# A change to a kernel

A Trainium2 kernel in raw Bass. Each change is traced through the code before it is run; then its result is given, and at the end why.

## The inputs

From the reference program:

~~~python
kernel_name = 'mk_decoder_postln_d1_seqx_r2_44c2c3'
~~~

The reference program's inputs, by name, type and shape:

~~~text
x: float32 [2, 1024, 512]
ctx_1024: float32 [2, 2048, 512]
L0_attn_Wq: float32 [512, 512]
L0_attn_bq: float32 [512]
L0_attn_Wk: float32 [512, 512]
L0_attn_bk: float32 [512]
L0_attn_Wv: float32 [512, 512]
L0_attn_bv: float32 [512]
L0_attn_Wo: float32 [512, 512]
L0_attn_bo: float32 [512]
L0_xattn_wq: float32 [512, 512]
L0_xattn_wk: float32 [512, 512]
L0_xattn_wv: float32 [512, 512]
L0_xattn_wo: float32 [512, 512]
L0_xattn_bo: float32 [512]
L0_ffn_router_w: float32 [512, 8]
L0_ffn_router_b: float32 [8]
L0_ffn_w1: float32 [8, 512, 1024]
L0_ffn_b1: float32 [8, 1024]
L0_ffn_w2: float32 [8, 1024, 512]
L0_ffn_b2: float32 [8, 512]
~~~

## The kernel

This version passes the check below. Parts that the changes do not touch are left out, as marked.

~~~python
import itertools
import numpy as np
from contextlib import ExitStack
import concourse.bass as bass
from concourse import mybir
F32 = mybir.dt.float32
F32R = mybir.dt.float32r
I32 = mybir.dt.int32
U32 = mybir.dt.uint32
ALU = mybir.AluOpType
ACT = mybir.ActivationFunctionType
AX = mybir.AxisListType
P = 128
B, T, M, D = 2, 1024, 2048, 512
# ... lines 15 to 17 left out
NC = D // P
NT = T // P
NTOK = B * T
MT = M // P
HALF = 512
NH = T // HALF
HT = NT // NH
MCH = M // HALF
E, F, TOPK = 8, 1024, 2
NF = F // P
CAP = -(-5 * NTOK * TOPK // (4 * E))
NS = CAP // P
SLOTS = E * CAP
COLS = E * NS
FAR = 8192
SCALE = float(DH) ** -0.5
EPS = 1e-5
STK = 3 * DH
SHIFT = 2
RSQRT_MAGIC = 0x5F3759DF
# ... lines 38 to 51 left out
EO = 3
TILES_Y = 2
FOUR = 4
PARTS = 3
PIECES_Y = B * NT // TILES_Y
HALF_Y = B * NT // 2
class Semaphore:
    def __init__(self, sem):
        self.sem, self.value = sem, 0
class Signal:
    def __init__(self, on, by=1):
        self.on, self.sem, self.by, self.at = on, on.sem, by, {}
    def expect(self, key):
        self.on.value += self.by
        self.at[key] = self.on.value
    def __getitem__(self, key):
        return self.sem, self.at[key if isinstance(key, tuple) else (key,)]
    def now(self):
        return self.sem, self.on.value
# ... lines 71 to 73 left out
    def wait_ge(self, sem, value):
        if self.seen.get(id(sem), 0) < value:
            self.seen[id(sem)] = value
            self.engine.wait_ge(sem, value)
class Steps:
    def __init__(self, engine, sem):
        self.engine, self.sem, self.value = engine, sem, 0
    def settle(self, instruction):
        instruction.then_inc(self.sem, 1)
        self.value += 1
        self.engine.wait_ge(self.sem, self.value)
class Shelf:
    def __init__(self, nc, at):
        self.nc, self.at = nc, at
    def __call__(self, name, shape, dt=F32):
        tensor = self.nc.alloc_sbuf_tensor_at(name, shape, dt, offset=self.at)
        size = 4 * int(np.prod(shape[1:]))
        self.at += -(-size // 32) * 32
        assert self.at <= self.nc.sbuf_top, name
        return tensor
def program(nc, t):
    ctx = ExitStack()
    with ctx:
        def signal(name, by=1):
            return Signal(Semaphore(ctx.enter_context(nc.semaphore(name))), by)
        def signals(name, n, by=1):
            return [signal(f"{name}{i}", by) for i in range(n)]
        def signals_on(name, n):
            on = Semaphore(ctx.enter_context(nc.semaphore(name)))
            return [Signal(on) for _ in range(n)]
# ... lines 104 to 112 left out
        y_rows = nc.dram_tensor("y_rows", (NTOK + P, D), F32).ap()
        x1_logit_parts = nc.dram_tensor("x1_logit_parts", (B, NH, P, HALF), F32).ap()
        pairs = [ctx.enter_context(nc.psum_tensor(f"banks{2 * i}", [P, 2, HALF], F32)) for i in range(4)]
        def bank(i):
            return pairs[i // 2][:, i % 2, :]
# ... lines 118 to 136 left out
        TAIL_BYTES = 50624
        tail_base = (nc.sbuf_top - TAIL_BYTES) // 32 * 32
        loop_base = -(-nc.sbuf_base // 32) * 32
        put = Shelf(nc, loop_base)
# ... lines 141 to 145 left out
        context_base = put.at
# ... lines 147 to 149 left out
        put = Shelf(nc, tail_base)
# ... lines 151 to 166 left out
        before = put("before", [P, HT + 1, E])
# ... lines 168 to 171 left out
        table = put("table", [P, 2, COLS])
        tok, tok_f = put("tok", [P, COLS], U32), put("tok_f", [P, COLS])
        log_parts = Shelf(nc, log_parts_at)("log_parts", [P, HALF])
        put = Shelf(nc, context_base)
# ... lines 176 to 180 left out
        put = Shelf(nc, loop_base)
# ... lines 182 to 205 left out
        put.at = context_base - 4 * P - 2 * 4 * HALF
        pre = [put(f"pre{i}", [P, HALF]) for i in range(2)]
        assert put.at <= context_base
        put = Shelf(nc, q_t_at)
# ... lines 210 to 212 left out
        put = Shelf(nc, loop_base)
        w_parts["xq"] = [put("wxq_hi", [P, NC, D], F32R), Shelf(nc, wxq_at)("wxq_lo", [P, NC, D], F32R)]
        w_raw["xq"] = wxq
        x1_parts = [put("x1_t_hi", [P, NC, HALF], F32R), Shelf(nc, x1_t_at)("x1_t_lo", [P, NC, HALF], F32R)]
        put = Shelf(nc, loop_base)
        w1_raw, w1_hi = put("w1_raw", [P, NC, F]), put("w1_hi", [P, NC, F], F32R)
        w2_raw = put("w2_raw", [P, NF, D])
# ... lines 220 to 226 stand in the diff
        b1c = put("b1c", [P, E, NF])
        assert put.at <= tail_base
        put = Shelf(nc, tail_base)
        hid_lo = put("hid_lo", [P, NF, CAP], F32R)
# ... lines 231 to 240 stand in the diff
        turns = [(n, h) for n in range(NG) for h in range(NH)] + \
                [(n, h) for h in range(NH) for n in range(NG, B * NG)]
        turn_of = {key: turn for turn, key in enumerate(turns)}
        stays = [n for i, (n, _) in enumerate(turns) if not i or turns[i - 1][0] != n]
        stay_of = list(itertools.accumulate(int(i > 0 and turns[i - 1][0] != n) for i, (n, _) in enumerate(turns)))
# ... lines 246 to 301 left out
        counts_zero, router_ready, folded = signals_on("fold_done", 3)
        fold_in = signal("fold_in", 2 * 16)
        folds_summed, folds_turned = signals_on("folds_summed", 2)
        fold_copied, parts_copied = signals_on("parts_copied", 2)
# ... lines 306 to 309 left out
        logits_done, logits_shifted, chosen_ready, before_ready, ranks_taken, hot_ready, table_added = \
            signals_on("routing_done", 7)
        x2_out = signals("x2_out", NH, 32)
        w1_in, w2_in, b2_in = signal("w1_in", 16), signal("w2_in", 16), signals("b2_in", 2, 16)
        b1_in = signal("b1_in", 16)
        tok_ready = signal("tok_ready")
        xg_in = signals("xg_in", NS, 16)
        xe_turned, xe_split_hi, xe_split = signal("xe_turned"), signal("xe_split_hi"), signal("xe_split")
        w1_split_hi, w2_split_hi = signals_on("experts_hi", 2)
# ... lines 319 to 325 stand in the diff
        final_act, final_dve = signal("final_act"), signal("final_dve")
        out_done = signals("out_done", 2, 16)
        dve_step, pool_step = (ctx.enter_context(nc.semaphore(n)) for n in ("dve_step", "pool_step"))
        signals_of = {
# ... lines 330 to 396 left out
            "fetch_b2": lambda e: (b2_in[e % 2],),
            "tokens": lambda: (tok_ready,),
            "gather": lambda e, i: (xg_in[i],),
            "turn_xe": lambda e, i: (xe_turned, xe_split_hi, xe_split),
            "split_w1": lambda e, c: (w1_split_hi, w1_split),
# ... lines 402 to 407 stand in the diff
            "final_act": lambda q: (final_act, out_done[0]),
            "final_dve": lambda q: (final_dve, out_done[1]),
        }
        emptied_by = {
            "keys": keys_biased, "values": values_done, "queries": queries_above, "kv": kv_added,
# ... lines 413 to 419 stand in the diff
        plan = []
        bank_of, held_before, holder = {}, {}, {}
        part_slot, part_before, part_last = {}, {}, [None, None]
        gates = {}
        def do(stage, *key, ring=None):
            unit = (stage, *key)
            if ring is not None:
                take_bank(unit, ring.next())
            if stage in SHARED:
                s = len(part_slot) % 2
                part_slot[unit], part_before[unit], part_last[s] = s, part_last[s], unit
            plan.append(unit)
            for x in signals_of[stage](*key) if stage in signals_of else ():
                x.expect(unit if stage in SHARED and x in (part_hi, part_lo, *part_out) else key)
# ... lines 434 to 701 left out
        def denominators(until):
            while pending and pending[0][0] <= until:
                _, t, s = pending.pop(0)
# ... lines 705 to 734 left out
        for _ in linear_attention_sums(0):
# ... lines 736 to 793 left out
        for turn, (n, h) in enumerate(turns):
# ... lines 795 to 899 left out
        up_ring, xe_ring, down_ring = Ring(0, 2), Ring(4, 5), Ring(6, 7)
        def gather(e, i):
# ... lines 902 to 909 left out
        for i in range(NS):
            gather(0, i)
        for i in range(NS):
            turn_xe(0, i)
# ... lines 914 to 925 stand in the diff
                gather(e + 2, i)
                do("down", e, i, ring=down_ring)
# ... lines 928 to 943 stand in the diff
                                                             (left[0][:, c], right[1][:, c]),
                                                             (left[1][:, c], right[0][:, c]))]
        def columns(parts, cols):
            return [part[:, :, cols] for part in parts]
# ... lines 948 to 960 left out
        def weight_free(name):
            last = B * NH - 1
            return {"ck": keys_summed, "cv": values_summed}[name][last, HT - 1]
# ... lines 964 to 967 left out
        def keys_of(t):
            return k_stack[stay_of[t] % 2]
# ... lines 970 to 978 stand in the diff
        block = ctx.enter_context(nc.Block())
        @block.tensor
        def _(_eng):
            pe = Waits(nc.tensor)
            def free_bank(*unit):
                if held_before[unit]:
                    pe.wait_ge(*emptied(held_before[unit]))
                return bank(bank_of[unit])
# ... lines 987 to 1078 left out
            def fold_turn():
# ... lines 1080 to 1183 left out
            def parts(b, h):
                for g in range(NG):
                    pe.wait_ge(*divided[turn_of[b * NG + g, h], HT - 1])
                pe.wait_ge(*folded[()])
                by_column_groups(bank(bank_of["parts", b, h]),
                                 [(head_w[:, g, :], heads_t[:, g, h * HALF:(h + 1) * HALF]) for g in range(NG)],
                                 start=False).then_inc(parts_summed.sem, 1)
            def logits(b, h):
                out = free_bank("logits", b, h)
                pe.wait_ge(*parts_copied[b, h])
# ... lines 1194 to 1196 left out
            def ranks(b, h):
# ... lines 1198 to 1212 left out
            def turn_xe(e, i):
                out = free_bank("turn_xe", e, i)
                pe.wait_ge(*xg_in[i][e, i])
                transpose_tile(out, xg[i]).then_inc(xe_turned.sem, 1)
            def up(e, f):
                first = bank_of["up", e, f] // 2
                free_bank("up", e, f)
                if f == 0:
                    pe.wait_ge(*w1_split[e, NC - 1])
                    pe.wait_ge(*xe_split[e, NS - 1])
                terms = [(w[:, c, tile_of(f)], x[:, c]) for c in range(NC)
                         for w, x in ((w1_hi, xe_hi), (w1_hi, xe_lo), (w1_lo, xe_hi))]
                for n, (w, x) in enumerate(terms):
                    for h in range(2):
# ... lines 1227 to 1234 stand in the diff
                    pe.wait_ge(*hid_split[e, f])
                    done = accumulate(out, [(a[:, f, tile_of(i)], w[:, f, :])
                                            for a, w in ((hid_hi, w2_hi), (hid_hi, w2_lo), (hid_lo, w2_hi))],
                                      start=f == 0, stop=f == NF - 1)
                done.then_inc(down_summed.sem, 1)
            here = {"keys": keys, "values": values, "queries": queries, "kv": kv_sums, "heads": heads,
                    "turn_heads": turn_heads, "project": project, "turn_x1": turn_x1, "xq": xq,
                    "ctx_k_first": ctx_k_first, "ctx_k": ctx_k, "ctx_v_first": ctx_v_first, "ctx_v": ctx_v,
                    "max": max_scores, "shift": shift, "score": score, "num": numerators, "den": denominators_of,
# ... lines 1244 to 1250 stand in the diff
        @block.vector
        def _(_eng):
            dve, V = Waits(nc.vector), nc.vector
            step = Steps(dve, dve_step)
            def pass_gate(name):
                for at in gates[name]:
                    dve.wait_ge(*at)
# ... lines 1258 to 1295 left out
            def queries(m, g):
# ... lines 1297 to 1300 left out
                V.tensor_scalar(low[s][:, :], bank(bank_of["queries", m, g]), bq_col[:, g:g + 1], 0.0,
                                ALU.add, ALU.min).then_inc(queries_below.sem, 1)
# ... lines 1303 to 1348 left out
            def project(b, n):
                row = x_nat[n // HT][:, n % HT, :]
# ... lines 1351 to 1355 left out
            def root_step(a, b, y):
                step.settle(V.tensor_tensor(b, y, y, ALU.mult))
                step.settle(V.tensor_tensor(b, b, a, ALU.mult))
                step.settle(V.scalar_tensor_tensor(y, b, 1.5, y, ALU.add, ALU.mult))
# ... lines 1360 to 1422 left out
            def fold_turn():
# ... lines 1424 to 1429 left out
            def rows(b, h, k, part):
                row = y_nat[:, k, :]
# ... lines 1432 to 1458 left out
            def logits(b, h):
# ... lines 1460 to 1462 left out
                V.tensor_tensor(lg[:, :, :], bank(bank_of["logits", b, h])[:, 0:HT * E]
                                .rearrange("p (n e) -> p n e", n=HT), sv[:, :, :], ALU.subtract) \
# ... lines 1465 to 1505 left out
            def ranks(b, h):
# ... lines 1507 to 1536 left out
                V.tensor_tensor(table[:, :, :], bank(bank_of["table", b, h])[:, 0:2 * COLS]
                                .rearrange("p (w c) -> p w c", w=2), table[:, :, :], ALU.add) \
                    .then_inc(table_added.sem, 1)
            def tokens():
                dve.wait_ge(*table_added[B - 1, NH - 1])
# ... lines 1542 to 1544 left out
                V.tensor_copy(tok[:, :], tok_f[:, :]).then_inc(tok_ready.sem, 1)
            def turn_xe(e, i):
                dve.wait_ge(*xe_split_hi[e, i])
                V.tensor_tensor(xe_lo[:, :, tile_of(i)],
                                bank(bank_of["turn_xe", e, i]).rearrange("p (c n) -> p c n", c=NC),
                                xe_hi[:, :, tile_of(i)].bitcast(F32), ALU.subtract).then_inc(xe_split.sem, 1)
            def split_w1(e, c):
                dve.wait_ge(*w1_split_hi[e, c])
                V.tensor_tensor(w1_lo[:, c, :], w1_raw[:, c, :], w1_hi[:, c, :].bitcast(F32), ALU.subtract) \
                    .then_inc(w1_split.sem, 1)
            def split_w2(e, f):
                dve.wait_ge(*w2_split_hi[e, f])
                V.tensor_tensor(w2_lo[:, f:f + 2, :], w2_raw[:, f:f + 2, :], w2_hi[:, f:f + 2, :].bitcast(F32),
                                ALU.subtract).then_inc(w2_split.sem, 1)
            def up(e, f):
# ... lines 1560 to 1562 left out
            def down(e, i):
                out = eo[(e * NS + i) % EO]
                turn = e * NS + i
                dve.wait_ge(*down_summed[e, i])
                dve.wait_ge(*b2_in[e % 2][e])
                if turn >= EO:
                    dve.wait_ge(*y_added[down_order[turn - EO]])
                V.tensor_tensor(out[:, :], bank(bank_of["down", e, i]), b2s[e % 2][:, :], ALU.add) \
                    .then_inc(eo_biased.sem, 1)
# ... lines 1572 to 1582 stand in the diff
                if q % (PIECES_Y // 2) == PIECES_Y // 2 - 1:
                    step.settle(done)
                    cols = slice((q + 1) * TILES_Y - HALF_Y, (q + 1) * TILES_Y)
                    a, y = root_a[:, cols], root_y[:, cols].bitcast(I32)
                    step.settle(V.tensor_scalar(a, mean_var_y[:, cols, 1], EPS, None, ALU.add))
                    step.settle(V.tensor_scalar(y, a.bitcast(I32), 1, None, ALU.logical_shift_right))
                    done = V.tensor_scalar(y, y, -1.0, float(RSQRT_MAGIC), ALU.mult, ALU.add)
                done.then_inc(final_stats.sem, 1)
# ... lines 1591 to 1597 stand in the diff
                    "fill_ones": fill_ones, "split_chunk": split_chunk, "split_weight": split_weight, "keys": keys,
                    "values": values, "queries": queries, "kv": kv_sums, "mask_kv": mask_kv, "heads": heads,
                    "turn_heads": turn_heads, "project": project, "norm1": norm1, "turn_x1": turn_x1, "max": take_max, "shift_high": shift_high,
                    "xq": lambda *key: split_part("xq", *key), "ctx_k": lambda *key: split_part("ctx_k", *key),
                    "add_pair": add_pair, "invert": invert, "zero_counts": zero_counts, "rows": rows,
                    "row_root": row_root, "row_shift": row_shift, "fold": fold, "fold_turn": fold_turn, "logits": logits,
# ... lines 1604 to 1610 stand in the diff
        @block.scalar
        def _(_eng):
            act, S = Waits(nc.scalar), nc.scalar
            def pass_gate(name):
                for at in gates[name]:
                    act.wait_ge(*at)
            def split_chunk(m, c):
# ... lines 1618 to 1620 left out
                S.activation(src_parts[m % 2][0][:, c, :], raw[m % 2][:, c, :], ACT.Copy).then_inc(chunk_hi.sem, 1)
            def split_weight(name, c):
# ... lines 1623 to 1625 left out
                if name == "xq":
                    act.wait_ge(*queries_summed[B * NH - 1, NG - 1])
                S.activation(w_parts[name][0][:, c, :], w_raw[name][:, c, :], ACT.Copy).then_inc(weight_hi.sem, 1)
            def keys(m, n):
                s = n % 2
                act.wait_ge(*keys_below[m, n])
                S.activation(low[s][:, :], low[s][:, :], ACT.Exp).then_inc(keys_exp.sem, 1)
# ... lines 1633 to 1639 left out
            def turn_heads(b, n):
                act.wait_ge(*att_turned[b, n])
                if b or n:
                    act.wait_ge(*projected[b, n - 1] if n else projected[b - 1, NT - 1])
                S.activation(att_t[0][:, :, :].rearrange("p g n -> p (g n)"), bank(bank_of["turn_heads", b, n]), ACT.Copy) \
                    .then_inc(att_t_hi.sem, 1)
            def turn_x1(b, h, k):
# ... lines 1647 to 1649 left out
                if b:
                    act.wait_ge(*queries_summed[B * NH - 1, NG - 1])
# ... lines 1652 to 1655 left out
            def split_part(summed, unit):
# ... lines 1657 to 1660 left out
                S.activation(out_parts[s][0][:, :], bank(bank_of[unit]), ACT.Copy).then_inc(part_hi.sem, 1)
            def xq(b, h, g):
                split_part(xq_summed[b, h, g], ("xq", b, h, g))
            def x1_logits(b, h):
# ... lines 1665 to 1669 left out
                S.activation(out_parts[s][0][:, :].bitcast(F32), bank(bank_of[unit]), ACT.Identity,
                             bias=first_lane[:, 0:1]).then_inc(part_hi.sem, 1)
# ... lines 1672 to 1710 left out
            def copy_num(t):
# ... lines 1712 to 1714 left out
                S.activation(num_c[t % 2][:, :], bank(NUM), ACT.Copy).then_inc(num_copied.sem, 1)
            def copy_den(t):
# ... lines 1717 to 1719 left out
                S.activation(den_c[:, :], bank(DEN), ACT.Copy).then_inc(den_copied.sem, 1)
            def x2(b, h, k):
                row = y_nat[:, k, :]
# ... lines 1723 to 1726 left out
            def fold():
                act.wait_ge(*folds_summed[()])
                S.activation(log_parts[:, :], bank(bank_of["fold",]), ACT.Copy).then_inc(fold_copied.sem, 1)
            def parts(b, h):
                act.wait_ge(*parts_summed[b, h])
                S.activation(log_parts[:, :], bank(bank_of["parts", b, h]), ACT.Copy).then_inc(parts_copied.sem, 1)
            def route_exp(b, h):
                act.wait_ge(*logits_shifted[b, h])
                S.activation(ex8[:, :, :], sv[:, :, :], ACT.Exp).then_inc(router_exp.sem, 1)
            def turn_xe(e, i):
                act.wait_ge(*xe_turned[e, i])
                if e:
                    act.wait_ge(*up_summed[e - 1, NF - 1])
# ... lines 1740 to 1742 left out
            def split_w1(e, c):
                act.wait_ge(*w1_in[e])
                if e:
                    act.wait_ge(*up_summed[e - 1, NF - 1])
                S.activation(w1_hi[:, c, :], w1_raw[:, c, :], ACT.Copy).then_inc(w1_split_hi.sem, 1)
            def split_w2(e, f):
                act.wait_ge(*w2_in[e])
                if e:
                    act.wait_ge(*down_summed[e - 1, NS - 1])
                S.activation(w2_hi[:, f:f + 2, :], w2_raw[:, f:f + 2, :], ACT.Copy).then_inc(w2_split_hi.sem, 1)
            def up(e, f):
                first = bank_of["up", e, f] // 2
                act.wait_ge(*up_summed[e, f])
                act.wait_ge(*b1_in[()])
                if e or f >= 2:
                    act.wait_ge(*hid_split[e, f - 2] if f >= 2 else hid_split[e - 1, NF - 2 + f])
                S.activation(hid[f % 2][:, :].rearrange("p (h n) -> p h n", h=2), pairs[first][:, :, 0:HC],
                             ACT.Gelu, bias=b1c[:, e, f:f + 1]).then_inc(hid_done.sem, 1)
                act.wait_ge(*hid_done[e, f])
                if e:
                    act.wait_ge(*down_summed[e - 1, NS - 1])
                S.activation(hid_hi[:, f, :], hid[f % 2][:, :], ACT.Copy).then_inc(hid_split_hi.sem, 1)
# ... lines 1765 to 1775 stand in the diff
                    "shift_high": shift_high, "shift": shift, "score": score, "copy_num": copy_num, "copy_den": copy_den, "x2": x2,
                    "x1_logits": x1_logits, "fold": fold, "parts": parts, "route_exp": route_exp, "turn_xe": turn_xe,
                    "split_w1": split_w1,
                    "split_w2": split_w2, "up": up, "final_act": final_act_rows}
# ... lines 1780 to 1782 left out
            act.wait_ge(*out_done[0].now())
        @block.gpsimd
        def _(_eng):
            pool, G = Waits(nc.gpsimd), nc.gpsimd
            def load_consts():
                for tile, src in ((identity, t["identity"]), (same_head, t["same_head"]), (head_of, t["head_of"]),
# ... lines 1789 to 1792 left out
                    G.dma_start(tile[:, :], src).then_inc(const_in.sem, 16)
                G.dma_start(router_bias[:, :], t["L0_ffn_router_b"].partition_broadcast(P)).then_inc(const_in.sem, 16)
                G.dma_start(router_pad[:, :, :], t["router_pad"].rearrange("(c p) e -> p c e", p=P)) \
                    .then_inc(const_in.sem, 16)
                G.dma_start(x2_rows[NTOK:, :], t["zeros"]).then_inc(scratch_init.sem, 16)
                G.dma_start(y_rows[NTOK:, :], t["zeros"]).then_inc(scratch_init.sem, 16)
            def pass_gate(name):
                for at in gates[name]:
                    pool.wait_ge(*at)
# ... lines 1802 to 1807 left out
            def add_head(t, s, j):
# ... lines 1809 to 1811 left out
                G.tensor_tensor(a[:, j, :], a[:, j, :], b[:, j, :], ALU.add).then_inc(pair_added.sem, 1)
# ... lines 1813 to 1827 left out
            def divide(t, k):
# ... lines 1829 to 1834 left out
                G.tensor_tensor(heads_t[:, g, h * HALF + k * P:h * HALF + (k + 1) * P],
                                num_c[t % 2][:, tile_of(k)], den_c[:, tile_of(k)], ALU.mult).then_inc(divided.sem, 1)
            def gather(e, i):
                pool.wait_ge(*scratch_init[()])
                pool.wait_ge(*tok_ready[()])
                for x in x2_out:
                    pool.wait_ge(*x.now())
                if e:
                    pool.wait_ge(*xe_turned[e - 1, i])
                turn = e * NS + i
                G.indirect_dma_start(out=xg[i][:, :], out_offset=None, in_=x2_rows,
                                     in_offset=bass.IndirectOffsetOnAxis(ap=tok[:, turn:turn + 1], axis=0)) \
                    .then_inc(xg_in[i].sem, 16)
            def down(e, i):
                turn = e * NS + i
                pool.wait_ge(*eo_ready[e, i])
                if turn:
                    pool.wait_ge(*y_added[down_order[turn - 1]])
# ... lines 1853 to 1858 stand in the diff
                step.settle(G.tensor_tensor(b, b, a, ALU.mult))
                step.settle(G.tensor_scalar(b, b, 1.5, None, ALU.add))
                step.settle(G.tensor_tensor(y, b, y, ALU.mult))
            def final_roots(half):
                cols = slice(half * HALF_Y, (half + 1) * HALF_Y)
                a, b, y = root_a[:, cols], root_b[:, cols], root_y[:, cols]
                pool.wait_ge(*final_stats[(half + 1) * PIECES_Y // 2 - 1])
                step.settle(G.tensor_scalar(a, a, -0.5, None, ALU.mult))
                for _ in range(3):
                    root_step(a, b, y)
                step.settle(G.tensor_tensor(b, mean_var_y[:, cols, 0], y, ALU.mult))
                G.tensor_scalar(neg_shift_y[:, cols], b, -1.0, None, ALU.mult).then_inc(final_root.sem, 1)
            here = {"gate_loop": pass_gate, "gate_second": pass_gate, "gate_experts": pass_gate, "gate_tail": pass_gate,
# ... lines 1872 to 1881 stand in the diff
            def pass_gate(name):
                for at in gates[name]:
                    sp.wait_ge(*at)
            def load_first(c):
                rows_of_chunk = tile_of(c)
                Q.dma_start(raw[0][:, c, :], chunks[0][rows_of_chunk, :]).then_inc(x_first[c].sem, 16)
                Q.dma_start(w_raw["k"][:, c, :], t["wk_t"][rows_of_chunk, :]).then_inc(wk_first[c].sem, 16)
            def load_values(c):
                Q.dma_start(w_raw["v"][:, c, :], t["wv_t"][tile_of(c), :]).then_inc(wv_first[c].sem, 16)
            def load_bias(n):
                if n == "q":
                    Q.dma_start(bq_col[:, :], t["bq_cols"]).then_inc(bias_in[n].sem, 16)
                else:
                    row = t["L0_xattn_bo"] if n == "xo" else t[f"L0_attn_b{n}"]
                    Q.dma_start(bias_rows[n][:, :], row.partition_broadcast(P)).then_inc(bias_in[n].sem, 16)
            def load_weight(name):
                src, tile = {"q": ("wq_t", w_raw["q"]), "o": ("wo_t", wo),
                             "xq": ("xwq_t", wxq), "ck": ("xwk_t", w_raw["ck"]), "cv": ("xwv_t", w_raw["cv"])}[name]
                if name in ("ck", "cv"):
                    sp.wait_ge(*kv_summed[B * NH - 1, NG - 1])
                Q.dma_start(tile[:, :, :], t[src].rearrange("(c p) n -> p c n", p=P)).then_inc(w_in[name].sem, 16)
            def load_chunk(m):
                if m == 1:
                    sp.wait_ge(*weight_lo["k", NC - 1])
                else:
                    sp.wait_ge(*chunk_lo[m - 2, NC - 1])
                Q.dma_start(raw[m % 2][:, :, :], chunks[m].rearrange("(c p) n -> p c n", p=P)) \
                    .then_inc(chunk_in[m % 2].sem, 16)
            def store_ones():
                sp.wait_ge(*ones_set[()])
# ... lines 1912 to 1914 left out
            def fetch_x(b, h):
                if b:
                    sp.wait_ge(*x1_out[h][b - 1, h])
                    sp.wait_ge(*x1_turned[b - 1, h, HT - 1])
                else:
                    sp.wait_ge(*weight_lo["q" if h else "v", NC - 1])
                Q.dma_start(x_nat[h][:, :, :], t["x"][b][h * HALF:(h + 1) * HALF, :]
                            .rearrange("(n p) d -> p n d", p=P)).then_inc(x_in[h].sem, 16)
            def store_x1(b, h):
                first = b * T + h * HALF
                sp.wait_ge(*x1_biased[b, h])
                Q.dma_start(x1_rows[first:first + HALF, :].rearrange("(n p) d -> p n d", p=P), x_nat[h][:, :, :]) \
                    .then_inc(x1_out[h].sem, 16)
            def store_parts(unit, dest):
                s = part_slot[unit]
                sp.wait_ge(*part_lo[unit])
                for part, tile in enumerate(out_parts[s]):
                    Q.dma_start(dest[part], tile[:, :].bitcast(F32)).then_inc(part_out[s].sem, 16)
# ... lines 1933 to 1976 left out
            def load_shift(t):
                sp.wait_ge(*shift_copied[t])
                sp.wait_ge(*max_taken[t, MCH - 1, HT - 1, HG - 1])
# ... lines 1980 to 1984 left out
            def load_fold():
                Q.dma_start(y_nat[:, :, :], t["xwo"].rearrange("(c p) n -> p c n", p=P)).then_inc(fold_in.sem, 16)
                Q.dma_start(bxo_cols[:, :], t["bxo_cols"]).then_inc(fold_in.sem, 16)
            def load_xwo():
                Q.dma_start(xwo[:, :, :], t["xwo_t"].rearrange("(c p) n -> p c n", p=P)).then_inc(xwo_in.sem, 16)
                for tile, src in ((earlier, t["earlier"]), (lane_no, t["lane_no"]), (col_no, t["col_no"])):
                    Q.dma_start(tile[:, :], src).then_inc(xwo_in.sem, 16)
            def fetch_parts(b, h):
                if b or h:
                    sp.wait_ge(*table_summed[(b, h - 1) if h else (b - 1, NH - 1)])
                else:
                    sp.wait_ge(*folds_turned[()])
                Q.dma_start(log_parts[:, :], x1_logit_parts[b, h]).then_inc(parts_in.sem, 16)
            def fetch_rows(b, h):
                if h:
                    sp.wait_ge(*x2_out[h - 1][b, h - 1])
                elif b:
                    sp.wait_ge(*x2_out[NH - 1][b - 1, NH - 1])
                else:
                    sp.wait_ge(*folds_summed[()])
                first = (b * NT + h * HT) * P
                Q.dma_start(y_nat[:, :, :], x1_rows[first:first + HT * P, :].rearrange("(n p) d -> p n d", p=P)) \
                    .then_inc(y_in[h].sem, 16)
            def store_x2(b, h):
                first = (b * NT + h * HT) * P
                sp.wait_ge(*x2_done[b, h, HT - 1])
# ... lines 2011 to 2013 left out
            def fetch_w1(e):
                if e:
                    sp.wait_ge(*w1_split[e - 1, NC - 1])
                else:
                    sp.wait_ge(*scored[LAST - 1, MT - 1, HG - 1])
                if e == 1:
                    sp.wait_ge(*xe_turned[0, NS - 1])
                Q.dma_start(w1_raw[:, :, :], t["L0_ffn_w1"][e].rearrange("(c p) f -> p c f", p=P)).then_inc(w1_in.sem, 16)
            def fetch_w2(e):
                if e:
                    sp.wait_ge(*w2_split[e - 1, NF - 2])
                Q.dma_start(w2_raw[:, :, :], t["L0_ffn_w2"][e].rearrange("(c p) d -> p c d", p=P)).then_inc(w2_in.sem, 16)
            def fetch_b1():
                Q.dma_start(b1c[:, :, :], t["b1_cols"]).then_inc(b1_in.sem, 16)
            def fetch_b2(e):
                if e >= 2:
# ... lines 2030 to 2042 stand in the diff
                    "ctx_k": ctx_k, "ctx_v": ctx_v, "load_k": load_k, "load_q": load_q, "load_v": load_v,
                    "one_rows": one_rows, "load_shift": load_shift, "load_fold": load_fold, "load_xwo": load_xwo, "fetch_rows": fetch_rows,
                    "fetch_parts": fetch_parts, "x1_logits": x1_logits,
                    "store_x2": store_x2, "fetch_w1": fetch_w1, "fetch_w2": fetch_w2, "fetch_b1": fetch_b1,
                    "fetch_b2": fetch_b2, "fetch_y": fetch_y, "final_dve": final_dve_rows}
# ... lines 2048 to 2050 left out
            sp.wait_ge(*out_done[1].now())
# ... lines 2052 to 2092 left out
~~~

## The check

Each version is built for the chip and then run in the instruction-level simulator with its race detector on. The run must end, and the outputs must be finite and agree with the reference within bounds. A version can fail by a data race, a semaphore race, a deadlock, NaN or inf, wrong values, a read of memory that it has not written, or a refusal by the build. The simulator fills memory that was never written with NaN and refuses most reads of bytes that still belong to an earlier tile.

## Change 1, to the kernel above

~~~diff
--- before.py
+++ after.py
@@ -220,7 +220,7 @@
         w2_hi, w2_lo = (put(f"w2_{n}", [P, NF, D], F32R) for n in ("hi", "lo"))
         xe_hi, xe_lo = (put(f"xe_{n}", [P, NC, CAP], F32R) for n in ("hi", "lo"))
         xg = [put(f"xg{i}", [P, D]) for i in range(NS)]
-        assert put.at <= context_base
+        experts_end = put.at
         put = Shelf(nc, context_base)
         w1_lo = put("w1_lo", [P, NC, F], F32R)
         hid_hi = put("hid_hi", [P, NF, CAP], F32R)
@@ -231,10 +231,12 @@
         hid = [put(f"hid{i}", [P, CAP]) for i in range(2)]
         eo = [put(f"eo{i}", [P, D]) for i in range(EO)]
         b2s = [put(f"b2s{i}", [P, D]) for i in range(2)]
-        yf = Shelf(nc, loop_base)("y_final", [P, B * NT, D])
-        put = Shelf(nc, tail_base)
         stats_y, mean_var_y = put("stats_y", [P, B * NT, 6]), put("mean_var_y", [P, B * NT, 2])
         root_a, root_b, root_y, neg_shift_y = (put(f"final_{n}", [P, B * NT]) for n in ("a", "b", "y", "shift"))
+        stats_s, mean_var_s = put("stats_s", [P, NS, 6]), put("mean_var_s", [P, NS, 2])
+        slot_a, slot_b, slot_y = (put(f"slot_{n}", [P, NS]) for n in ("a", "b", "y"))
+        yf_halves = [Shelf(nc, experts_end)("y_final0", [P, HALF_Y, D]), Shelf(nc, loop_base)("y_final1", [P, HALF_Y, D])]
+        assert experts_end + 4 * HALF_Y * D <= context_base
         chunks = [t["x_t"][b][:, h * HALF:(h + 1) * HALF] for b in range(B) for h in range(NH)] + \
                  [t["ctx_t"][b][:, c * HALF:(c + 1) * HALF] for b in range(B) for c in range(MCH)]
         groups = [(b, g) for b in range(B) for g in range(NG)]
@@ -319,7 +321,8 @@
         w1_split, w2_split = signals_on("experts_split", 2)
         up_summed, hid_done = signal("up_summed"), signal("hid_done")
         hid_split_hi, hid_split = signal("hid_split_hi"), signal("hid_split")
-        down_summed, eo_biased, eo_ready = signal("down_summed"), signal("eo_biased"), signal("eo_ready")
+        down_summed, slot_out = signal("down_summed"), signal("slot_out", 16)
+        eo_biased, eo_ready, slot_ready = signals_on("eo_done", 3)
         y_added = signal("y_added", 16)
         yf_in = signals("yf_in", PIECES_Y, 16)
         final_stats, final_root = signal("final_stats"), signal("final_root")
@@ -402,6 +405,9 @@
             "split_w2": lambda e, f: (w2_split_hi, w2_split),
             "up": lambda e, f: (up_summed, hid_done, hid_split_hi, hid_split),
             "down": lambda e, i: (down_summed, eo_biased, eo_ready, y_added),
+            "finish": lambda e, i: (down_summed, eo_biased, slot_ready),
+            "scatter": lambda e, i: (slot_out,),
+            "gather_y": lambda e, i: (xg_in[i],),
             "fetch_y": lambda q: (yf_in[q],),
             "final_stats": lambda q: (final_stats,),
             "final_root": lambda half: (final_root,),
@@ -413,7 +419,7 @@
             "heads": heads_scaled, "turn_heads": att_t_done, "project": row_added, "turn_x1": x1_t_done,
             "xq": part_lo, "ctx_k": part_lo, "ctx_v": ctx_v_copied, "max": max_taken, "shift": shift_copied,
             "score": exp_done, "num": num_copied, "den": den_copied, "rows": xo_added, "fold": fold_copied,
-            "fold_turn": folded, "parts": parts_copied, "logits": logits_done, "ranks": ranks_taken,
+            "fold_turn": folded, "parts": parts_copied, "logits": logits_done, "ranks": ranks_taken, "finish": eo_biased,
             "table": table_added, "x1_logits": part_hi, "turn_xe": xe_split, "up": hid_done, "down": eo_biased,
         }
         SHARED = ("xq", "x1_logits", "ctx_k")
@@ -914,12 +920,27 @@
             gather(1, i)
         fetch("fetch_w1", 1)
         plan.append(("gate_tail", "tail"))
+        def normalise(half):
+            for q in range(PIECES_Y // 4):
+                do("final_act", half * PIECES_Y // 2 + q)
+                do("final_dve", half * PIECES_Y // 2 + PIECES_Y // 4 + q)
         for e in range(E):
             do("fetch_b2", e)
+            last = e == E - 1
+            if last:
+                for q in range(PIECES_Y):
+                    do("fetch_y", q)
+                for i in range(NS):
+                    do("gather_y", E, i)
             for f in range(NF):
                 do("up", e, f, ring=up_ring)
                 if f < NF // 2:
                     do("split_w2", e, 2 * f)
+                elif last:
+                    do("final_stats", f - NF // 2)
+            if last:
+                do("final_root", 0)
+                break
             fetch("fetch_w2", e + 1)
             for i in range(NS):
                 turn_xe(e + 1, i)
@@ -928,16 +949,18 @@
                 if i < NC and e + 1 < E:
                     do("split_w1", e + 1, i)
             fetch("fetch_w1", e + 2)
-        for q in range(PIECES_Y):
-            do("fetch_y", q)
-        for q in range(PIECES_Y):
-            do("final_stats", q)
-            if q % (PIECES_Y // 2) == PIECES_Y // 2 - 1:
-                do("final_root", q // (PIECES_Y // 2))
-        for half in range(2):
-            for q in range(PIECES_Y // 4):
-                do("final_act", half * PIECES_Y // 2 + q)
-                do("final_dve", half * PIECES_Y // 2 + PIECES_Y // 4 + q)
+        for i in range(NS):
+            if i < 2:
+                for q in range(PIECES_Y // 4):
+                    do("final_stats", PIECES_Y // 2 + i * PIECES_Y // 4 + q)
+            if i == 1:
+                do("final_root", 1)
+                normalise(0)
+            if i == 2:
+                normalise(1)
+            do("finish", E - 1, i, ring=down_ring)
+            for k in range(i + 1) if i == 2 else range(i, i + 1) if i > 2 else ():
+                do("scatter", E - 1, k)
         down_order = [u[1:] for u in plan if u[0] == "down"]
         def three_passes(left, right):
             return [(a, b_) for c in range(NC) for a, b_ in ((left[0][:, c], right[0][:, c]),
@@ -970,9 +993,14 @@
         def probs_of(t, s):
             four, place = divmod(t * MT + s, FOUR)
             return probs[(four - (0, 3, 4, 7)[place]) % len(probs)]
+        def tile_y(n):
+            return yf_halves[n // HALF_Y][:, n % HALF_Y, :]
+        def piece_y(q):
+            first = q * TILES_Y % HALF_Y
+            return yf_halves[q * TILES_Y // HALF_Y][:, first:first + TILES_Y, :]
+        all_out_rows = t["out"].rearrange("b s d -> (b s) d")
         def out_rows(q):
-            rows_of_all = t["out"].rearrange("b s d -> (b s) d")
-            return rows_of_all[q * TILES_Y * P:(q + 1) * TILES_Y * P, :].rearrange("(n p) d -> p n d", p=P)
+            return all_out_rows[q * TILES_Y * P:(q + 1) * TILES_Y * P, :].rearrange("(n p) d -> p n d", p=P)
         def probs_before(t, s):
             earlier_step = t * MT + s - (13 if s % 2 else 5)
             return divmod(earlier_step, MT) if earlier_step >= 0 else None
@@ -1227,8 +1255,11 @@
                         done = nc.tensor.matmul(pairs[first][:, h, 0:HC], w, x[:, h * HC:(h + 1) * HC],
                                                 start=n == 0, stop=n == len(terms) - 1)
                 done.then_inc(up_summed.sem, 1)
+            def finish(e, i):
+                down_products(e, i, free_bank("finish", e, i))
             def down(e, i):
-                out = free_bank("down", e, i)
+                down_products(e, i, free_bank("down", e, i))
+            def down_products(e, i, out):
                 if i == 0:
                     pe.wait_ge(*w2_split[e, NF - 2])
                 for f in range(NF):
@@ -1244,7 +1275,7 @@
                     "rows_first": rows_first, "rows": rows, "parts_first": parts_first, "parts": parts,
                     "x1_logits": x1_logits, "fold": fold, "fold_turn": fold_turn, "logits": logits, "ranks": ranks,
                     "table": table_sums, "turn_xe": turn_xe,
-                    "up": up, "down": down}
+                    "up": up, "down": down, "finish": finish}
             for stage, *key in plan:
                 if stage in here:
                     here[stage](*key)
@@ -1572,11 +1603,33 @@
                 dve.wait_ge(*eo_biased[e, i])
                 V.tensor_scalar(out[:, :], out[:, :], table[:, 1, turn:turn + 1], None, ALU.mult) \
                     .then_inc(eo_ready.sem, 1)
+            def finish(e, i):
+                turn = e * NS + i
+                out, row, a, b, y = eo[turn % EO], xg[i][:, :], slot_a[:, i:i + 1], slot_b[:, i:i + 1], slot_y[:, i:i + 1]
+                dve.wait_ge(*down_summed[e, i])
+                dve.wait_ge(*b2_in[e % 2][e])
+                if i < EO:
+                    dve.wait_ge(*y_added[down_order[turn - EO]])
+                V.tensor_tensor(out[:, :], bank(bank_of["finish", e, i]), b2s[e % 2][:, :], ALU.add) \
+                    .then_inc(eo_biased.sem, 1)
+                dve.wait_ge(*eo_biased[e, i])
+                dve.wait_ge(*xg_in[i][E, i])
+                step.settle(V.scalar_tensor_tensor(row, out[:, :], table[:, 1, turn:turn + 1], row, ALU.mult, ALU.add))
+                step.settle(V.bn_stats(stats_s[:, i, :], row))
+                step.settle(V.bn_aggr(mean_var_s[:, i, :], stats_s[:, i, :]))
+                step.settle(V.tensor_scalar(a, mean_var_s[:, i, 1:2], EPS, None, ALU.add))
+                step.settle(V.tensor_scalar(y.bitcast(I32), a.bitcast(I32), 1, None, ALU.logical_shift_right))
+                step.settle(V.tensor_scalar(y.bitcast(I32), y.bitcast(I32), -1.0, float(RSQRT_MAGIC),
+                                            ALU.mult, ALU.add))
+                step.settle(V.tensor_scalar(a, a, -0.5, None, ALU.mult))
+                for _ in range(3):
+                    root_step(a, b, y)
+                V.tensor_scalar(row, row, mean_var_s[:, i, 0:1], y, ALU.subtract, ALU.mult).then_inc(slot_ready.sem, 1)
             def final_statistics(q):
                 dve.wait_ge(*yf_in[q][q])
                 tiles = range(q * TILES_Y, (q + 1) * TILES_Y)
                 for n in tiles:
-                    done = V.bn_stats(stats_y[:, n, :], yf[:, n, :])
+                    done = V.bn_stats(stats_y[:, n, :], tile_y(n))
                 step.settle(done)
                 for n in tiles:
                     done = V.bn_aggr(mean_var_y[:, n, :], stats_y[:, n, :])
@@ -1591,7 +1644,7 @@
             def final_dve_rows(q):
                 dve.wait_ge(*final_root[q // (PIECES_Y // 2)])
                 for n in range(q * TILES_Y, (q + 1) * TILES_Y):
-                    done = V.tensor_scalar(yf[:, n, :], yf[:, n, :], mean_var_y[:, n, 0:1], root_y[:, n:n + 1],
+                    done = V.tensor_scalar(tile_y(n), tile_y(n), mean_var_y[:, n, 0:1], root_y[:, n:n + 1],
                                            ALU.subtract, ALU.mult)
                 done.then_inc(final_dve.sem, 1)
             here = {"gate_loop": pass_gate, "gate_second": pass_gate, "gate_experts": pass_gate, "gate_tail": pass_gate,
@@ -1604,7 +1657,7 @@
                     "route_top": route_top, "route_counts": route_counts, "route_weights": route_weights,
                     "ranks": ranks, "route_slots": route_slots, "hot": hot, "table": table_sums, "tokens": tokens,
                     "turn_xe": turn_xe, "split_w1": split_w1, "split_w2": split_w2, "up": up,
-                    "down": down, "final_stats": final_statistics, "final_dve": final_dve_rows}
+                    "down": down, "finish": finish, "final_stats": final_statistics, "final_dve": final_dve_rows}
             for stage, *key in plan:
                 if stage in here:
                     here[stage](*key)
@@ -1765,11 +1818,11 @@
             def final_act_rows(q):
                 act.wait_ge(*final_root[q // (PIECES_Y // 2)])
                 for n in range(q * TILES_Y, (q + 1) * TILES_Y):
-                    done = S.activation(yf[:, n, :], yf[:, n, :], ACT.Identity, bias=neg_shift_y[:, n:n + 1],
+                    done = S.activation(tile_y(n), tile_y(n), ACT.Identity, bias=neg_shift_y[:, n:n + 1],
                                         scale=root_y[:, n:n + 1])
                 done.then_inc(final_act.sem, 1)
                 act.wait_ge(*final_act[q])
-                S.dma_start(out_rows(q), yf[:, q * TILES_Y:(q + 1) * TILES_Y, :]).then_inc(out_done[0].sem, 16)
+                S.dma_start(out_rows(q), piece_y(q)).then_inc(out_done[0].sem, 16)
             here = {"gate_loop": pass_gate, "gate_second": pass_gate, "gate_experts": pass_gate, "gate_tail": pass_gate,
                     "split_chunk": split_chunk, "split_weight": split_weight, "keys": keys, "queries": queries,
                     "turn_heads": turn_heads, "turn_x1": turn_x1, "xq": xq, "ctx_k": ctx_k, "ctx_v": ctx_v,
@@ -1853,6 +1906,21 @@
                 G.indirect_dma_start(out=y_rows, in_=eo[turn % EO][:, :], in_offset=None, compute_op=ALU.add,
                                      out_offset=bass.IndirectOffsetOnAxis(ap=tok[:, turn:turn + 1], axis=0)) \
                     .then_inc(y_added.sem, 16)
+            def gather_y(e, i):
+                turn = (E - 1) * NS + i
+                pool.wait_ge(*y_added[down_order[-1]])
+                pool.wait_ge(*xe_turned[E - 1, i])
+                G.indirect_dma_start(out=xg[i][:, :], out_offset=None, in_=y_rows,
+                                     in_offset=bass.IndirectOffsetOnAxis(ap=tok[:, turn:turn + 1], axis=0)) \
+                    .then_inc(xg_in[i].sem, 16)
+            def scatter(e, i):
+                turn = e * NS + i
+                pool.wait_ge(*slot_ready[e, i])
+                for x in out_done:
+                    pool.wait_ge(*x.now())
+                G.indirect_dma_start(out=all_out_rows, in_=xg[i][:, :], in_offset=None,
+                                     out_offset=bass.IndirectOffsetOnAxis(ap=tok[:, turn:turn + 1], axis=0),
+                                     bounds_check=NTOK - 1, oob_is_err=False).then_inc(slot_out.sem, 16)
             step = Steps(pool, pool_step)
             def root_step(a, b, y):
                 step.settle(G.tensor_tensor(b, y, y, ALU.mult))
@@ -1872,10 +1940,11 @@
                     "final_root": final_roots,
                     "load_consts": load_consts, "fetch_x": fetch_x, "shift_low": shift_low, "add_head": add_head, "add_four": add_four,
                     "store_x1": store_x1, "divide": divide,
-                    "gather": gather, "down": down}
+                    "gather": gather, "gather_y": gather_y, "down": down, "scatter": scatter}
             for stage, *key in plan:
                 if stage in here:
                     here[stage](*key)
+            pool.wait_ge(*slot_out.now())
         @block.sync
         def _(_eng):
             sp, Q = Waits(nc.sync), nc.sync
@@ -2030,13 +2099,15 @@
                     sp.wait_ge(*eo_biased[e - 2, NS - 1])
                 Q.dma_start(b2s[e % 2][:, :], t["L0_ffn_b2"][e].partition_broadcast(P)).then_inc(b2_in[e % 2].sem, 16)
             def fetch_y(q):
-                sp.wait_ge(*y_added.now())
+                sp.wait_ge(*y_added[down_order[-1]])
+                if q >= PIECES_Y // 2:
+                    sp.wait_ge(*w1_split[E - 1, NC - 1])
                 first = q * TILES_Y
-                Q.dma_start(yf[:, first:first + TILES_Y, :], y_rows[first * P:(first + TILES_Y) * P, :]
+                Q.dma_start(piece_y(q), y_rows[first * P:(first + TILES_Y) * P, :]
                             .rearrange("(n p) d -> p n d", p=P)).then_inc(yf_in[q].sem, 16)
             def final_dve_rows(q):
                 sp.wait_ge(*final_dve[q])
-                Q.dma_start(out_rows(q), yf[:, q * TILES_Y:(q + 1) * TILES_Y, :]).then_inc(out_done[1].sem, 16)
+                Q.dma_start(out_rows(q), piece_y(q)).then_inc(out_done[1].sem, 16)
             here = {"gate": pass_gate, "gate_second": pass_gate, "gate_sp": pass_gate, "gate_tail": pass_gate,
                     "load_first": load_first, "load_values": load_values, "load_bias": load_bias, "load_weight": load_weight,
                     "load_chunk": load_chunk, "store_ones": store_ones, "fetch_x": fetch_x, "store_x1": store_x1, "xq": xq,
~~~

### Trace

1. Inventory, in diff order.
   - Expert shelf: the assert becomes `experts_end = put.at`. `stats_y` and its companions move behind `b2s`. New `stats_s`, `mean_var_s` and `slot_*` tiles. `yf` is split into `y_final0` at `experts_end` and `y_final1` at `loop_base`, with a new assert.
   - Signals: `slot_out`; `eo_biased`, `eo_ready` and `slot_ready` share `eo_done`. New stages are `finish`, `scatter` and `gather_y`.
   - Plan: the last expert fetches y early, overlaps statistics, and replaces `down` by `finish` and `scatter`.
   - PE: `down_products`, `finish`. DVE: `finish`, `tile_y`. ACT: `tile_y`, `piece_y`. Pool: `gather_y`, `scatter`, a final wait. SP: `fetch_y` waits.

2. Constants. CAP = 20480/32 = 640, NS = 5, COLS = 40, NF = 8, NC = 4, PIECES_Y = 8, HALF_Y = 8, and `down_order` has 35 entries, (0,0) to (6,4).

3. Do the y tiles overwrite live data? `y_final1` is 8·512·4 = 16384 bytes at `loop_base`, exactly `w1_raw`. Its last reader is `split_w1(7,3)` on DVE, after ACT's high half. `fetch_y` for q ≥ 4 has `sp.wait_ge(*w1_split[E - 1, NC - 1])`, which closes it. `y_final0` lies past all `xg` tiles, and its fetch waits for `y_added[down_order[-1]]`, the sum of (6,4).

4. Plan order by hand. At e = 7, all `fetch_y` and `gather_y` are listed, then `up`. f = 4..7 gives `final_stats` 0..3, then `final_root(0)`. Trip i = 0 gives stats 4, 5; i = 1 gives 6, 7, root 1 and `normalise(0)`; i = 2 gives `normalise(1)`, finish 2, and scatters 0, 1, 2; i = 3 and 4 scatter themselves. Roots wait for final_stats[3] and [7], both listed earlier. Can the scatter hang on `out_done`? The DVE pieces 2, 3, 6, 7 precede finish 2, and both roots precede the Pool scatters, so no cycle appears.

5. Does `gather_y` race? It writes `xg[i]` after `xe_turned[E - 1, i]`, the PE read of the old tile. It reads `y_rows` after the last accumulation, and every accumulation is chained by `y_added[down_order[turn - 1]]`. Expert 7 adds nothing to `y_rows`, so the concurrent `fetch_y` reads meet only reads.

6. `finish` on DVE. Turns 35..39 use eo slots 2, 0, 1, 2, 0. For i < 3 it waits for entries 32..34 of `down_order`, the three scatters that read these slots. For i ≥ 3 the former reader is a settled DVE instruction. `xg_in[i][E, i]` precedes the read of `row`. The root has a = −0.5(var+eps), y from the magic number, b first written by `root_step`; each link is settled. The last operation's pointer scalars are both fp32 [P,1]. The operand forms match the mean and variance layout of `final_statistics`.

7. Can `eo_done` be met by a wrong increment? All three signals are incremented by DVE, in plan order: biased 1, ready 2, and so on. The Trainium skill's PSUM page calls the VectorE queue strict FIFO, and its engine updates fire on completion. A later count therefore implies the earlier one.

8. `scatter` writes `out` after both `out_done[...]` totals, taken by `now()` after the whole plan. Two scatters have no wait between them, but slots of one expert name different tokens, and padding goes past `NTOK - 1` and is skipped. Whether the detector judges an indirect write by its actual rows cannot be read from the code. `slot_out` is awaited at its full 80.

9. PE banks: `finish` has an emptied_by entry, `eo_biased`, so a reused bank 6 or 7 waits for the DVE read. `w2_split[7, 6]` is awaited at i = 0.

10. Tail space in bytes: hid_lo 20480, hid 5120, eo 6144, b2s 4096 make 35840. The new tiles add 384 + 128 + 256 + 128 + 64 + 96 = 1056, ending at 36896 of 50624. The offset of `table` and `tok` stands in lines left out.

11. Main space. Loop shelf: w1_raw, w1_hi, w2_raw, w2_hi and w2_lo are 5·16384 = 81920; xe is 2·10240 = 20480; xg is 5·2048 = 10240. `experts_end` is `loop_base` + 112640. The new assert demands `context_base` ≥ `loop_base` + 129024.

12. Upper bound on `context_base`. The context shelf holds w1_lo 16384, hid_hi 20480 and b1c 256, together 37120, and `assert put.at <= tail_base` stays. `tail_base` is `nc.sbuf_top` − 50624. So both asserts hold only if `sbuf_top` − `loop_base` ≥ 129024 + 37120 + 50624 = 216768 bytes.

13. The Trainium skill's SBUF page gives 224 KiB active less 16 KiB of DMA descriptor scratch, about 208 KiB, 212992 bytes. The demand exceeds that by 3776 bytes before the constants under `loop_base` (identity and others) are counted. Before the change the same sum was 200384, leaving 12608 for them, which is consistent with a passing kernel. Only a scratch made smaller in lines left out would make room: 229376 − 216768 = 12608 bytes at most for scratch and constants together.

14. Weighing. Ordering, values and plan order all close; the riskiest new access is the scatter into `out`, closed by the `out_done` waits. The byte sum does not close under the documented capacity: `assert experts_end + 4 * HALF_Y * D <= context_base` would stop the build before anything runs. The doubt left is the unseen scratch size. The forecast is a refusal by the build.

Verdict before the run: the build refuses it (chance of passing: 45 in 100).

### Result

The version passed the check.

## Why change 1 passed

A near version deadlocked:

~~~text
DeadlockException: Deadlock detected!
simulate(): machine quiescent with 46 timeline(s) still parked — deadlock:
  core 0 I-11317: parked on SemWait { wait: SyncWait { sync_type: semaphore, id: 238, ant_name: Some("eo_done"), wait_mode: sem_ge_imm, wait_value: Some(75), wait_reg: None }, receive_overhead_ns: 29 }
  core 0 I-11334
~~~

From that version to this one:

~~~diff
--- before.py
+++ after.py
@@ -406,5 +406,6 @@
             "up": lambda e, f: (up_summed, hid_done, hid_split_hi, hid_split),
             "down": lambda e, i: (down_summed, eo_biased, eo_ready, y_added),
-            "finish": lambda e, i: (down_summed, eo_biased, slot_ready, slot_out),
+            "finish": lambda e, i: (down_summed, eo_biased, slot_ready),
+            "scatter": lambda e, i: (slot_out,),
             "gather_y": lambda e, i: (xg_in[i],),
             "fetch_y": lambda q: (yf_in[q],),
@@ -959,4 +960,6 @@
                 normalise(1)
             do("finish", E - 1, i, ring=down_ring)
+            for k in range(i + 1) if i == 2 else range(i, i + 1) if i > 2 else ():
+                do("scatter", E - 1, k)
         down_order = [u[1:] for u in plan if u[0] == "down"]
         def three_passes(left, right):
@@ -1911,5 +1914,5 @@
                                      in_offset=bass.IndirectOffsetOnAxis(ap=tok[:, turn:turn + 1], axis=0)) \
                     .then_inc(xg_in[i].sem, 16)
-            def finish(e, i):
+            def scatter(e, i):
                 turn = e * NS + i
                 pool.wait_ge(*slot_ready[e, i])
@@ -1938,5 +1941,5 @@
                     "load_consts": load_consts, "fetch_x": fetch_x, "shift_low": shift_low, "add_head": add_head, "add_four": add_four,
                     "store_x1": store_x1, "divide": divide,
-                    "gather": gather, "gather_y": gather_y, "down": down, "finish": finish}
+                    "gather": gather, "gather_y": gather_y, "down": down, "scatter": scatter}
             for stage, *key in plan:
                 if stage in here:
~~~

The easiest place to break was the Pool queue's place for the scatters. Each one executes `for x in out_done: pool.wait_ge(*x.now())`, the total over all eight output pieces. Pieces 4 to 7 wait for `final_root[1]`, and Pool itself computes that root.

The near version ran this body as Pool's `finish`. Plan order put `finish` 0 before `do("final_root", 1)`. Pool waited there for stores that needed a root further down its own queue. DVE then stopped in `normalise(1)`, at the wait for that root.

The message fits. 35 downs put two increments each on `eo_done`, making 70. Finishes 0 and 1 make 74, so 75 is `eo_biased` of finish 2, which DVE never reached. The parked wait is likely PE's in finish 4, which reuses finish 2's bank from `Ring(6, 7)`.

Here the separate `scatter` is listed only from i == 2 on, after `final_root` 1 and `normalise(1)`, so every increment Pool waits for comes from work ahead of it. The deciding rule is in the code: each engine walks `plan` in order, and a wait blocks everything behind it.

On a chip. No chip run of this version is shown, and a pass in the simulator leaves that open.

The trace in hindsight. Step 13 went wrong. Its sums are right: `assert experts_end + 4 * HALF_Y * D <= context_base` and `assert put.at <= tail_base` together need 216768 bytes above `loop_base`. It then used the SBUF page's 208 KiB as the limit. The first assert compares addresses counted up from `loop_base`; the second compares with `tail_base`, which is derived from `nc.sbuf_top`, and no printed line sets that to 208 KiB.

The pass shows that at least 216768 bytes existed, which disagrees with the page's 16 KiB reserve for this build. The page's 224 KiB active size leaves at most 12608 bytes for scratch and the tiles below. Step 13 computed this room itself and step 14 still forecast a refusal. The printed code showed only that the limit was `nc.sbuf_top`, so the sum was an open doubt and could not support a finding.

Step 4 was sound: it placed both roots ahead of the Pool scatters, exactly what the near version lacked. The other steps' counts recompute correctly. The trace named no second fault.

To carry over. When an engine's stage waits on a signal's final total through `now()`, check that every producer of that total, including work on the same engine, is listed earlier in the plan. Measure a space sum against the limit the assert names (`nc.sbuf_top`); a documented approximate capacity is not that limit.
